# A change to a kernel

A Trainium2 kernel in raw Bass. Each change is traced through the code before it is run; then its result is given, and at the end why.

## The inputs

From the reference program:

~~~python
kernel_name = 'mk_perceiver_d1_seqx_r2_420c5b'
~~~

The reference program's inputs, by name, type and shape:

~~~text
x: float32 [8, 64, 512]
ctx_1024: float32 [8, 1601, 512]
L0_xattn_Wq: float32 [512, 512]
L0_xattn_Wk: float32 [512, 512]
L0_xattn_Wv: float32 [512, 512]
L0_xattn_gru_wih: float32 [1536, 512]
L0_xattn_gru_whh: float32 [1536, 512]
L0_xattn_gru_bih: float32 [1536]
L0_xattn_gru_bhh: float32 [1536]
L0_xattn_slot_norm_w: float32 [512]
L0_xattn_input_norm_w: float32 [512]
L0_attn_Wqkv: float32 [1536, 512]
L0_attn_bqkv: float32 [1536]
L0_attn_Wo: float32 [512, 512]
L0_attn_bo: float32 [512]
L0_ffn_router_w: float32 [512, 8]
L0_ffn_router_b: float32 [8]
L0_ffn_routed_w1: float32 [8, 512, 256]
L0_ffn_routed_w3: float32 [8, 512, 256]
L0_ffn_routed_w2: float32 [8, 256, 512]
L0_ffn_shared_w1: float32 [2, 512, 256]
L0_ffn_shared_w3: float32 [2, 512, 256]
L0_ffn_shared_w2: float32 [2, 256, 512]
~~~

## The kernel

This version passes the check below. Parts that the changes do not touch are left out, as marked.

~~~python
from contextlib import ExitStack
import concourse.bass as bass
from concourse import mybir
F32 = mybir.dt.float32
F16 = mybir.dt.float16
I32 = mybir.dt.int32
ALU = mybir.AluOpType
ACT = mybir.ActivationFunctionType
AX = mybir.AxisListType.X
P = 128
B, K, D, M = 8, 64, 512, 1601
DC = D // P
# ... lines 13 to 20 left out
ROWS = B * K
RT = ROWS // P
# ... lines 23 to 34 left out
NE, NS = 8, 2
# ... lines 36 to 38 left out
class Steps:
    def __init__(self, eng, sem):
        self.eng, self.sem, self.base, self.n = eng, sem, 0, 0
# ... lines 42 to 45 left out
    def after(self, n):
        self.eng.wait_ge(self.sem, self.base + n)
def rsqrt(dve, st, v, y, t):
    st.after(st(dve.tensor_scalar(y.bitcast(I32), v.bitcast(I32), -0.5, MAGIC, ALU.mult, ALU.add)))
    for _ in range(3):
        st.after(st(dve.tensor_tensor(t, y, y, ALU.mult)))
        st.after(st(dve.scalar_tensor_tensor(t, t, -0.5, v, ALU.mult, ALU.mult)))
        st.after(st(dve.scalar_tensor_tensor(y, t, 1.5, y, ALU.add, ALU.mult)))
# ... lines 54 to 61 left out
def normalise(dve, st, src, dst, mv, small, ready):
    var, rstd, tmp = (small[:, j] for j in range(3))
    st.after(st(dve.tensor_scalar(var, mv[:, :, 1], LN_EPS, None, ALU.add)))
    rsqrt(dve, st, var, rstd, tmp)
    for t in range(RT):
        dve.tensor_scalar(dst[:, t], src[:, t], mv[:, t, 0:1], rstd[:, t:t + 1], ALU.subtract,
                          ALU.mult).then_inc(ready, 1)
# ... lines 69 to 87 left out
def prepare_weights(nc, w, c, dram, slots, xr, big):
    sems = []
    with ExitStack() as ctx:
        def sb(name, shape, dt=F32):
            return ctx.enter_context(nc.sbuf_tensor(name, shape, dt))
        def sem(name):
            sems.append(nc.alloc_semaphore(name=name))
            return sems[-1]
        bank = ctx.enter_context(nc.psum_tensor("w_bank", [P, 8, 512], F32))
# ... lines 97 to 168 left out
        def _(pool):
# ... lines 170 to 175 left out
            pool.affine_select(out=c.ident32[:], in_=c.ident32[:], compare_op=ALU.not_equal, fill=1.0,
                               base=0, pattern=[[-1, P]], channel_multiplier=1).then_inc(consts_done, 1)
# ... lines 178 to 180 left out
        def _(act):
# ... lines 182 to 189 left out
            def folded_row(f):
                act.wait_ge(folded_f32, f + 1)
                act.copy(fold_dst(f, 0), f32row[:, f % 2]).then_inc(folded_hi, 1)
            for kind, k in order:
                if kind == "fold":
                    folded_row(k)
                    if k == TURN_X:
                        for t in range(RT):
                            act.wait_ge(xT_done, t + 1)
                            act.copy(slots[:, t].rearrange("p c r -> p (c r)"), bank[:, 2 + t % 2, :]).then_inc(h0_ready, 1)
# ... lines 200 to 211 left out
        def _(dve):
            st = Steps(dve, dve_done)
            def split_raw(j):
# ... lines 215 to 217 left out
                dve.scalar_tensor_tensor(lo, src, WS, hi, ALU.mult, ALU.subtract).then_inc(qkv_split, 1)
            def turned_block(t):
                dve.wait_ge(turned_hi, t + 1)
                dve.scalar_tensor_tensor(turn_dst(t, 1), turned_view(t), WS, turn_dst(t, 0), ALU.mult,
                                         ALU.subtract).then_inc(turned_lo, 1)
            def folded_row(f):
# ... lines 224 to 226 left out
                if f < DC:
                    dve.scalar_tensor_tensor(f32row[:, f % 2], bank[:, f % 2, :], w_slot[:, f:f + 1], w_in_row,
                                             ALU.mult, ALU.mult).then_inc(folded_f32, 1)
                else:
                    dc = (f - DC) % DC
                    dve.tensor_scalar(f32row[:, f % 2], bank[:, f % 2, :], w_in[:, dc:dc + 1], None,
                                      ALU.mult).then_inc(folded_f32, 1)
            def folded_low(f):
                dve.wait_ge(folded_hi, f + 1)
                dve.tensor_tensor(fold_dst(f, 1), f32row[:, f % 2], fold_dst(f, 0), ALU.subtract).then_inc(folded_lo, 1)
# ... lines 237 to 242 left out
            st(dve.tensor_scalar(vecs[:, 0:2 * DC], vecs[:, 0:2 * DC], 1.0 / WS, None, ALU.mult))
            st(dve.tensor_tensor(c.b_rz[:], bih[:, 0:8], bhh[:, 0:8], ALU.add))
# ... lines 245 to 308 left out
def slot_attention(nc, w, c, dram, slots, rows, big, e):
    with ExitStack() as ctx:
        def sb(name, shape, dt=F32):
            return ctx.enter_context(nc.sbuf_tensor(name, shape, dt))
        def sem(name):
            return ctx.enter_context(nc.semaphore(name))
# ... lines 315 to 376 left out
        def _(sp):
# ... lines 378 to 386 left out
            for n in range(NS):
# ... lines 388 to 390 left out
        def _(act):
            def slots_out(n, src):
                act.copy(hs[n][:, 0], src).then_inc(h_hi[n], 1)
                act.activation(hn_xn[n][:, 0:DC * K].rearrange("p (c k) -> p c k", c=DC), src,
                               ACT.Square).then_inc(h_sq[n], 1)
            def first_slots(pair, n):
                slots_out(n, whole(pair, n))
                act.copy(h[n][:], whole(pair, n)).then_inc(h_first[n], 1)
# ... lines 399 to 402 left out
            def tile_out(pair, n, t):
                act.wait_ge(tile_turned[n], pair * MT + t + 1)
                act.copy(ctxT[n][:, t].rearrange("p s c m -> p (s c m)").bitcast(F32),
                         score[n][:, t % 2 * 512:t % 2 * 512 + 512]).then_inc(turned_out[n], 1)
            def exponentials(n, step):
                act.wait_ge(shifted[n], step)
                act.activation(e32[n], e32[n], ACT.Exp, scale=SLOT_SCALE).then_inc(expd[n], 1)
            def attn_high(n, step):
                act.wait_ge(attn_f32[n], step)
                act.copy(attn[n][:, 0], e32[n]).then_inc(attn_hi[n], 1)
# ... lines 413 to 471 left out
        def _(dve):
            st = Steps(dve, dve_done)
            def slots_low(n, event, src):
                dve.wait_ge(h_hi[n], event)
                dve.tensor_tensor(hs[n][:, 1], src, hs[n][:, 0], ALU.subtract).then_inc(h_lo[n], 1)
            def norms(pair, n, a, b):
                dve.wait_ge(squares[n], pair * MT + b)
                st.after(st(dve.tensor_scalar(ssq[n][:, a:b], ssq[n][:, a:b], 1.0 / D, RMS_EPS, ALU.mult, ALU.add)))
                rsqrt(dve, st, ssq[n][:, a:b], rrow[n][:, a:b], rtmp[n][:, a:b])
            def low_tiles(pair, a, b):
                for t in range(a, b):
                    dve.wait_ge(tile_high, pair * MT + t + 1)
                    dve.scalar_tensor_tensor(ctxn[1][:, t, 1], raw(1, t), rrow[1][:, t:t + 1], ctxn[1][:, t, 0],
                                             ALU.mult, ALU.subtract).then_inc(tile_split[1], 1)
            def split_tiles(n, a, b):
                high = {}
                for t in range(a, b + 1):
                    if t < b:
                        high[t] = st(dve.tensor_scalar(ctxn[n][:, t, 0], raw(n, t), rrow[n][:, t:t + 1], None, ALU.mult))
                    if t > a:
                        st.after(high[t - 1])
                        dve.scalar_tensor_tensor(ctxn[n][:, t - 1, 1], raw(n, t - 1), rrow[n][:, t - 1:t],
                                                 ctxn[n][:, t - 1, 0], ALU.mult, ALU.subtract).then_inc(tile_split[n], 1)
            def q_out(n, step):
                v, y, t = (small[n][:, j] for j in range(3))
                dve.wait_ge(q_done[n], step)
                st.after(st(dve.tensor_scalar(v, score[n][:, 768:832], WS * WS / D, RMS_EPS * WS * WS, ALU.mult, ALU.add)))
                rsqrt(dve, st, v, y, t)
                st.after(st(dve.tensor_tensor(f32t[n][:], score[n][:, 512:768].rearrange("p (c k) -> p c k", c=DC),
                                              y.unsqueeze(1).to_broadcast([P, DC, K]), ALU.mult)))
                st.after(st(dve.tensor_copy(qs[n][:, 0], f32t[n][:])))
                dve.tensor_tensor(qs[n][:, 1], f32t[n][:], qs[n][:, 0], ALU.subtract).then_inc(q_split[n], 1)
            def softmax_shift(n, step):
                s = score[n][:, 0:MT * K].rearrange("p (t k) -> p t k", k=K)
                dve.wait_ge(scored[n], step)
                st.after(st(dve.tensor_reduce(rowmax[n][:], s, AX, ALU.max)))
                dve.tensor_tensor(e32[n], s, rowmax[n][:].unsqueeze(2).to_broadcast([P, MT, K]),
                                  ALU.subtract).then_inc(shifted[n], 1)
            def softmax_norm(n, step):
                dve.wait_ge(expd[n], step)
                st.after(st(dve.tensor_reduce(rowsum[n][:], e32[n], AX, ALU.add)))
                st.after(st(dve.reciprocal(rowsum[n][:], rowsum[n][:])))
                dve.scalar_tensor_tensor(e32[n], e32[n], AS, rowsum[n][:].unsqueeze(2).to_broadcast([P, MT, K]),
                                         ALU.mult, ALU.mult).then_inc(attn_f32[n], 1)
            def softmax_low(n, step):
                dve.wait_ge(attn_hi[n], step)
                dve.tensor_tensor(attn[n][:, 1], e32[n], attn[n][:, 0], ALU.subtract).then_inc(attn_lo[n], 1)
            def attn_sums(n, step):
                s = attn_sum[n]
                st.after(st(dve.tensor_reduce(s[:], e32[n][:, 0:MT - 1].rearrange("p t k -> p k t"), AX, ALU.add)))
                dve.tensor_tensor(s[0:TAIL], s[0:TAIL], e32[n][0:TAIL, MT - 1], ALU.add).then_inc(attn_summed[n], 1)
            def update_out(n, step):
                r = small[n][:, 0]
                dve.wait_ge(updated[n], step)
                st.after(st(dve.tensor_scalar(r, score[n][:, 256:320], RMS_EPS * AS, None, ALU.add)))
                st.after(st(dve.reciprocal(r, r)))
                st.after(st(dve.tensor_tensor(f32t[n][:], score[n][:, 0:256].rearrange("p (c k) -> p c k", c=DC),
                                              r.unsqueeze(1).to_broadcast([P, DC, K]), ALU.mult)))
                st.after(st(dve.tensor_copy(us[n][:, 0], f32t[n][:])))
                dve.tensor_tensor(us[n][:, 1], f32t[n][:], us[n][:, 0], ALU.subtract).then_inc(u_split[n], 1)
            def gates_in(n, step):
                dve.wait_ge(gated[n], step)
                for part, dst, bias in ((0, rz[n], c.b_rz), (1, hn_xn[n], c.b_n)):
                    ins = dve.scalar_tensor_tensor(dst.rearrange("p (c k) -> p c k", k=K),
                                                   gate[n][:, part, :].rearrange("p (c k) -> p c k", k=K), 1.0 / WS,
                                                   bias[:].unsqueeze(2).to_broadcast([P, 2 * DC, K]), ALU.mult, ALU.add)
                ins.then_inc(gates_f32[n], 1)
            def candidate(n, step):
                f = f32t[n][:].rearrange("p c k -> p (c k)")
                dve.wait_ge(rz_tanh[n], step)
                st.after(st(dve.scalar_tensor_tensor(f, rz[n][:, 0:256], 1.0, hn_xn[n][:, 0:256], ALU.add, ALU.mult)))
                dve.scalar_tensor_tensor(f, f, 0.5, hn_xn[n][:, 256:512], ALU.mult, ALU.add).then_inc(cand_sum[n], 1)
            def new_slots(n, step, dst):
                diff, z = (rz[n][:, a:a + 256].rearrange("p (c k) -> p c k", c=DC) for a in (0, 256))
                dve.wait_ge(cand_tanh[n], step)
                st.after(st(dve.tensor_tensor(diff, h[n][:], cand[n][:], ALU.subtract)))
                st.after(st(dve.scalar_tensor_tensor(diff, z, 1.0, diff, ALU.add, ALU.mult)))
                dve.scalar_tensor_tensor(dst, diff, 0.5, cand[n][:], ALU.mult, ALU.add).then_inc(h_new[n], 1)
            def pair_rounds(pair, has_next):
                st.base, st.n = MT + 2 * 11 + pair * PAIR_OWN, 0
# ... lines 552 to 622 left out
        def _(pe):
# ... lines 624 to 668 left out
            def update(step, n):
# ... lines 670 to 672 left out
                first = True
                for dc in range(DC):
                    for t in range(MT):
                        for a, b in split_passes(lambda i: ctxn[n][0:rows[t], t, i, dc * P:(dc + 1) * P],
                                                 lambda i: attn[n][0:rows[t], i, t]):
                            mm = pe.matmul(score[n][:, dc * K:(dc + 1) * K], a, b, start=first, stop=True,
                                           skip_group_check=True)
                            first = False
# ... lines 681 to 719 left out
def project_qkv(nc, c, dram, slots, rows, folded, wT, woT, big):
    with ExitStack() as ctx:
        def sb(name, shape, dt=F32):
            return ctx.enter_context(nc.sbuf_tensor(name, shape, dt))
        def sem(name):
            return ctx.enter_context(nc.semaphore("p_" + name))
        bank = ctx.enter_context(nc.psum_tensor("p_bank", [P, 8, 512], F32))
        xn = slots[:].rearrange("p t c r -> p t (c r)")
        xT = sb("p_xT", [P, 2, DC, ROWS], F16)
# ... lines 729 to 735 left out
        wo_in, b_in, h_rows, x_rows, xn_ready, x_turned, x_hi, x_lo, turned, turned_hi, turned_lo, \
            b_turned, b_out, projected, proj_out, moved, dve_done = (sem(n) for n in (
                "wo_in", "b_in", "h_rows", "x_rows", "xn_ready", "x_turned", "x_hi", "x_lo", "turned",
# ... lines 739 to 755 left out
        def _(act):
# ... lines 757 to 765 left out
            for t in range(RT):
                act.wait_ge(x_turned, t + 1)
                act.copy(xT[:, 0, :, t * P:(t + 1) * P], bank[:, t, :].rearrange("p (c r) -> p c r", c=DC)).then_inc(x_hi, 1)
# ... lines 769 to 775 left out
        def _(dve):
            st = Steps(dve, dve_done)
            dve.wait_ge(big.x_in, 16)
            for t in range(RT):
                dve.wait_ge(h_rows, t + 1)
                dve.tensor_tensor(rows[:, t], bank[:, t, :], rows[:, t], ALU.add).then_inc(x_rows, 1)
            dve.wait_ge(x_rows, RT)
            layernorm(dve, st, rows, xn, stats, mv, small, xn_ready)
            def turned_low(j):
                dve.wait_ge(turned_hi, j + 1)
                dve.scalar_tensor_tensor(turned_dst(j, 1), bank[:, 4 + j % 4, :].rearrange("p (c g) -> p c g", c=DC),
                                         WS, turned_dst(j, 0), ALU.mult, ALU.subtract).then_inc(turned_lo, 1)
            for j in range(AHEAD):
                turned_low(j)
            for t in range(RT):
                dve.wait_ge(x_hi, t + 1)
                dve.tensor_tensor(xT[:, 1, :, t * P:(t + 1) * P], bank[:, t, :].rearrange("p (c r) -> p c r", c=DC),
                                  xT[:, 0, :, t * P:(t + 1) * P], ALU.subtract).then_inc(x_lo, 1)
# ... lines 794 to 798 left out
        def _(pe):
# ... lines 800 to 820 left out
            pe.wait_ge(x_lo, RT)
# ... lines 822 to 824 left out
            for j in range(NJ):
# ... lines 826 to 830 left out
                for dc in range(DC):
                    for a, b in split_passes(lambda i: wT[:, i, dc, j * P:(j + 1) * P], lambda i: xT[:, i, dc, :]):
# ... lines 833 to 835 left out
def head_attention(nc, c, dram, slots, rows, folded, woT, big, ex):
    qT, kT, vT = folded
    with ExitStack() as ctx:
        def sb(name, shape, dt=F32):
            return ctx.enter_context(nc.sbuf_tensor(name, shape, dt))
        def sem(name):
            return ctx.enter_context(nc.semaphore("t_" + name))
# ... lines 843 to 845 left out
        yb = ctx.enter_context(nc.psum_tensor("t_y", [P, 512], F32))
# ... lines 847 to 880 left out
        def _(act):
            def side_by_side(src, k):
                return src[:, :, 64 * k:64 * k + 64].rearrange("e c (m r) -> e m c r", r=4)
            def q_block(k):
                if k >= 2:
                    act.wait_ge(scored, k - 1)
                act.copy(q_heads[:, k % 2].rearrange("e m (c r) -> e m c r", r=4), side_by_side(qT, k)).then_inc(q_ready, 1)
            def v_block(k):
                if k >= 2:
                    act.wait_ge(v_turned, k - 1)
                act.copy(v_heads[:, k % 2].rearrange("e g (h c r) -> e (g h) c r", h=2, r=4),
                         side_by_side(vT, k)).then_inc(v_ready, 1)
            def v_in(k):
# ... lines 894 to 896 left out
                act.copy(v[:, k % 2].rearrange("p g e -> p (g e)"), vb[:, 0:GB * HD]).then_inc(v_out, 1)
            def probs_turned(k):
                for j in range(2):
# ... lines 900 to 902 left out
                    act.copy(pT[:, k % 2, 4 * j:4 * j + 4, :].rearrange("p g q -> p (g q)"), probT[:, j, :]).then_inc(pT_out, 1)
            def vals_high(t):
                act.wait_ge(moved[t], 64)
                act.copy(valsS[:, 0, :, t * P:(t + 1) * P], valsT[:, :, t * P:(t + 1) * P]).then_inc(vals_hi, 1)
            def exponentials(k):
                act.wait_ge(shifted, k + 1)
                ek = e[:, k % 2].rearrange("p g k -> p (g k)")
                act.activation(ek, ek, ACT.Exp, scale=HEAD_SCALE).then_inc(expd, 1)
# ... lines 911 to 929 left out
        def _(dve):
            st = Steps(dve, dve_done)
            def add_bo():
                dve.wait_ge(bo_in, 16)
                for t in range(RT):
                    dve.tensor_tensor(rows[:, t], rows[:, t], bo_row[:], ALU.add).then_inc(bo_added, 1)
            def shift(k):
                s = score[:, k % 2, :].rearrange("p (g k) -> p g k", k=64)
                dve.wait_ge(scored, k + 1)
                st.after(st(dve.tensor_reduce(stat[:, k % 2, 0], s, AX, ALU.max)))
                dve.tensor_tensor(e[:, k % 2], s, stat[:, k % 2, 0].unsqueeze(2).to_broadcast([P, GB, 64]),
                                  ALU.subtract).then_inc(shifted, 1)
            def norm(k):
                dve.wait_ge(expd, k + 1)
                total = stat[:, k % 2, 1]
                st.after(st(dve.tensor_reduce(total, e[:, k % 2], AX, ALU.add)))
                st.after(st(dve.reciprocal(total, total)))
# ... lines 947 to 950 left out
                for g in range(2):
                    half = slice(64 * g, 64 * g + 64)
                    ins = dve.tensor_tensor(prob[half, k % 2, :, half], e[half, k % 2],
                                            total[half].unsqueeze(2).to_broadcast([64, GB, 64]), ALU.mult)
# ... lines 955 to 961 left out
            def vals_low(t):
                dve.wait_ge(vals_hi, t + 1)
                dve.tensor_tensor(valsS[:, 1, :, t * P:(t + 1) * P], valsT[:, :, t * P:(t + 1) * P],
                                  valsS[:, 0, :, t * P:(t + 1) * P], ALU.subtract).then_inc(vals_lo, 1)
            def add_y(t):
                dve.wait_ge(y_done, t + 1)
                dve.wait_ge(bo_added, RT)
                dve.scalar_tensor_tensor(rows[:, t], yb[:], 1.0 / WS, rows[:, t], ALU.mult, ALU.add).then_inc(y_out, 1)
# ... lines 970 to 990 left out
        def _(pe):
# ... lines 992 to 1026 left out
            def project(t):
# ... lines 1028 to 1031 left out
                for dc in range(DC):
                    for a, b in split_passes(lambda i: valsS[:, i, dc, t * P:(t + 1) * P], lambda i: woT[:, i, dc, :]):
                        mm = pe.matmul(yb[:], a, b, start=(n == 0), stop=(n == 3 * DC - 1))
# ... lines 1035 to 1054 left out
    eng.dma_start(e.raw[:, slot, 2].rearrange("p (c n) -> p c n", c=src.shape[1]), src).then_inc(e.w2_in[slot], 16)
def experts(nc, c, dram, rows, out, e):
    with ExitStack() as ctx:
        def sb(name, shape, dt=F32):
            return ctx.enter_context(nc.sbuf_tensor(name, shape, dt))
        def sem(name):
            return ctx.enter_context(nc.semaphore("e_" + name))
        yb = ctx.enter_context(nc.psum_tensor("e_y", [P, RT, D], F32))
        hid = ctx.enter_context(nc.psum_tensor("e_hid", [P, 2, HH, ROWS], F32))
        xn = sb("e_xn", [P, RT, D])
        xT = sb("e_xT", [P, DC, ROWS])
        xs = sb("e_xs", [P, 2, DC, ROWS], F16)
        small = sb("e_small", [P, 3, RT])
        rw = sb("e_rw", [P, DC, NE])
        rb_row = sb("e_rb_row", [P, NE])
        rank = sb("e_rank", [P, NE])
        lg = sb("e_lg", [P, RT, NE])
        key = sb("e_key", [P, RT, NE])
        pick1 = sb("e_pick1", [P, RT, NE])
        pick2 = sb("e_pick2", [P, RT, NE])
        rest = sb("e_rest", [P, RT, NE])
        col = sb("e_col", [P, 4, RT])
        gT = sb("e_gT", [NE, 2, ROWS], F16)
        sel = sb("e_sel", [NE, NE, P], F16)
        gate_row = sb("e_gate_row", [P, NE, ROWS])
        raw = e.raw
        ws = sb("e_ws", [P, 2, 2, 3, 1024], F16)
        th = sb("e_th", [P, HH * ROWS])
        gs = sb("e_gs", [P, 2, 2, HH, ROWS], F16)
        x_ready, x_turned, x_out, x_hi, x_lo, r_in, routed, router_out, gexp_in, gexp_out, gates_out, g_turned, gT_hi, gT_lo, \
            spread, spread_out, w13_hi, w13_lo, w2_hi, w2_lo, hid_done, tanhd, hid_read, g_f32, g_hi, g_lo, y_done, y_last, y_out, o_out, \
            consts, dve_done = (sem(n) for n in (
                "x_ready", "x_turned", "x_out", "x_hi", "x_lo", "r_in", "routed", "router_out", "gexp_in", "gexp_out",
                "gates_out", "g_turned", "gT_hi", "gT_lo", "spread", "spread_out", "w13_hi", "w13_lo", "w2_hi", "w2_lo", "hid_done", "tanhd",
                "hid_read", "g_f32", "g_hi", "g_lo", "y_done", "y_last", "y_out", "o_out", "consts", "dve_done"))
        def experts_in_turn(eng, base, body):
            for n in range(NS):
                body(n, 0, n % 2, n, False)
            with eng.Fori(0, NE // 2 - 1) as i:
                base(i)
                for u in range(2):
                    body(NS + 2 * i + u, i + 1, u, 2 * i + u, True)
            base(NE // 2 - 1)
            for u in range(2):
                body(NS + NE - 2 + u, NE // 2, u, NE - 2 + u, True)
        def left(n, ahead):
            return not isinstance(n, int) or n + ahead < NS + NE
        block = ctx.enter_context(nc.Block())
        @block.sync
        def _(sp):
            sp.dma_start(rw[:], dram.router_w.rearrange("(c p) n -> p c n", p=P)).then_inc(r_in, 16)
            sp.dma_start(rb_row[:], dram.router_b.partition_broadcast(P)).then_inc(r_in, 16)
            with sp.Fori(0, NE // 2) as i:
                for u in range(2):
                    n = NS + 2 * i + u
                    sp.wait_ge(w13_lo, n - 1)
                    load_w13(sp, dram.routed, 2 * i + u, e, u)
                    sp.wait_ge(w2_lo, n - 1)
                    load_w2(sp, dram.routed, 2 * i + u, e, u)
            for t in range(RT):
                sp.wait_ge(y_out, t + 1)
                sp.dma_start(out.rearrange("b k d -> (b k) d")[t * P:(t + 1) * P, :], rows[:, t]).then_inc(o_out, 16)
            sp.wait_ge(o_out, 16 * RT)
        @block.gpsimd
        def _(pool):
            for n in range(NE):
                pool.memset(rank[:, n:n + 1], float(NE - n)).then_inc(consts, 1)
        @block.scalar
        def _(act):
            def high_w13(n, turn, slot):
                act.wait_ge(e.w13_in[slot], (turn + 1) * 32)
                if not isinstance(n, int) or n >= 2:
                    act.wait_ge(hid_done, n - 1)
                act.activation(ws[:, slot, 0, 0:2], raw[:, slot, 0:2], ACT.Copy, scale=WS).then_inc(w13_hi, 1)
            def high_w2(n, turn, slot):
                act.wait_ge(e.w2_in[slot], (turn + 1) * 16)
                if not isinstance(n, int) or n >= 2:
                    act.wait_ge(y_done, n - 1)
                act.activation(ws[:, slot, 0, 2], raw[:, slot, 2], ACT.Copy, scale=WS).then_inc(w2_hi, 1)
            high_w13(0, 0, 0)
# ... lines 1135 to 1146 stand in the diff
                               scale=0.5 / (WS * WS)).then_inc(spread_out, 1)
            def expert(n, turn, slot, ex, is_routed):
                act.wait_ge(hid_done, n + 1)
# ... lines 1150 to 1156 stand in the diff
                        gates_spread(m)
                act.wait_ge(g_f32, n + 1)
# ... lines 1159 to 1164 stand in the diff
        @block.vector
        def _(dve):
            st = Steps(dve, dve_done)
            normalise(dve, st, rows, xn, e.mv, small, x_ready)
            def low_w13(n, slot):
                dve.wait_ge(w13_hi, n + 1)
                dve.scalar_tensor_tensor(ws[:, slot, 1, 0:2], raw[:, slot, 0:2], WS, ws[:, slot, 0, 0:2], ALU.mult,
                                         ALU.subtract).then_inc(w13_lo, 1)
            def low_w2(n, slot):
                dve.wait_ge(w2_hi, n + 1)
# ... lines 1175 to 1215 stand in the diff
                    dve.tensor_tensor(th[:], th[:], h3, ALU.mult).then_inc(hid_read, 1)
                    dve.wait_ge(hid_read, n + 1)
                    gr = gate_row[:, bass.ds(ex, 1)].rearrange("p a t -> p (a t)").unsqueeze(1).to_broadcast([P, HH, ROWS])
                    dve.tensor_tensor(th[:].rearrange("p (c t) -> p c t", c=HH), th[:].rearrange("p (c t) -> p c t", c=HH),
                                      gr, ALU.mult).then_inc(g_f32, 1)
                else:
                    dve.scalar_tensor_tensor(th[:], th[:], 0.5 * GS / (WS * WS), h3, ALU.mult, ALU.mult).then_inc(hid_read, 1)
                    dve.wait_ge(hid_read, n + 1)
                    dve.nop().then_inc(g_f32, 1)
                if left(n, 1):
                    low_w2(n + 1, 1 - slot)
# ... lines 1227 to 1236 stand in the diff
                dve.scalar_tensor_tensor(rows[:, t], yb[:, t, :], 1.0 / (WS * GS), rows[:, t], ALU.mult,
                                         ALU.add).then_inc(y_out, 1)
        @block.tensor
        def _(pe):
            for t in range(RT):
                pe.wait_ge(x_ready, t + 1)
# ... lines 1243 to 1255 stand in the diff
                if not (isinstance(n, int) and n == 0):
                    pe.wait_ge(hid_read, n)
                for j in range(2):
                    for hc in range(HH):
                        k = 0
                        for dc in range(DC):
                            at = dc * HH * P + hc * P
                            for a, b in split_passes(lambda i: ws[:, slot, i, j, at:at + P], lambda i: xs[:, i, dc, :]):
                                mm = pe.matmul(hid[:, j, hc, :], a, b, start=(k == 0), stop=(k == 3 * DC - 1))
                                k += 1
                mm.then_inc(hid_done, 1)
            def down(n, slot, first, last):
                pe.wait_ge(w2_hi, n + 1)
                pe.wait_ge(w2_lo, n + 1)
                pe.wait_ge(g_hi, n + 1)
                pe.wait_ge(g_lo, n + 1)
                for t in range(RT):
                    k = 0
                    for hc in range(HH):
                        for a, b in split_passes(lambda i: gs[:, slot, i, hc, t * P:(t + 1) * P],
                                                 lambda i: ws[:, slot, i, 2, hc * D:(hc + 1) * D]):
                            mm = pe.matmul(yb[:, t, :], a, b, start=(first and k == 0), stop=(last and k == 5),
                                           skip_group_check=True)
                            k += 1
                    if last:
# ... lines 1281 to 1289 stand in the diff
            mm.then_inc(g_turned, 1)
            pe.wait_ge(gT_lo, 1)
            def spread_gates(n):
                if n >= RT:
                    pe.wait_ge(spread_out, n - RT + 1)
                for i in range(2):
                    mm = pe.matmul(yb[:, (n + 2) % RT, :], sel[:, n, :], gT[:, i], start=(i == 0), stop=(i == 1))
# ... lines 1297 to 1303 stand in the diff
                for u in range(2):
                    n = NS + 2 * i + u
                    hidden(n, u)
                    down(n - 1, (u + 1) % 2, False, False)
            down(NS + NE - 1, 1, False, True)
class Named:
    pass
def perceiver_kernel(nc, x, ctx_1024, Wq, Wk, Wv, gru_wih, gru_whh, gru_bih, gru_bhh, slot_norm_w, input_norm_w,
                     Wqkv, bqkv, Wo, bo, router_w, router_b, routed_w1, routed_w3, routed_w2,
                     shared_w1, shared_w3, shared_w2, out):
    dram = Named()
    dram.x, dram.ctx, dram.Wq, dram.Wk, dram.Wv = x, ctx_1024, Wq, Wk, Wv
    dram.gru_wih, dram.gru_whh, dram.gru_bih, dram.gru_bhh = gru_wih, gru_whh, gru_bih, gru_bhh
    dram.slot_norm_w, dram.input_norm_w = slot_norm_w, input_norm_w
    dram.Wqkv, dram.bqkv, dram.Wo, dram.bo = Wqkv, bqkv, Wo, bo
    dram.router_w, dram.router_b = router_w, router_b
    dram.routed, dram.shared = (routed_w1, routed_w3, routed_w2), (shared_w1, shared_w3, shared_w2)
    with ExitStack() as ctx:
        def sb(name, shape, dt):
            return ctx.enter_context(nc.sbuf_tensor(name, shape, dt))
        def sem(name):
            return ctx.enter_context(nc.semaphore(name))
        c = Named()
        c.ident32, c.ident16 = sb("ident32", [P, P], F32), sb("ident16", [P, P], F16)
        c.ones32, c.ones16 = sb("ones32", [P, P], F32), sb("ones16", [P, P], F16)
        c.b_rz, c.b_n = sb("b_rz", [P, 2 * DC], F32), sb("b_n", [P, 2 * DC], F32)
        slots = sb("slots", [P, RT, DC, P], F32)
        rows = sb("rows", [P, RT, D], F32)
        big = Named()
        big.ctxT = [sb(f"ctxT{n}", [P, MT, 2, DC, P], F16) for n in range(2)]
        big.tail = [sb(f"tail{n}", [P, D], F32) for n in range(2)]
        big.ctx_in = [[sem(f"ctx_in{g}_{n}") for n in range(2)] for g in range(2)]
        big.ssq = [sb(f"ssq{n}", [P, MT], F32) for n in range(2)]
        big.squares = [sem(f"squares{n}") for n in range(2)]
        big.wqkv_in = sem("wqkv_in")
        big.x_in = sem("x_again_in")
        e = Named()
        e.raw = words(big.ctxT[1])[:, 0:6 * 1024].rearrange("p (s j n) -> p s j n", s=2, j=3)
        e.stats = sb("e_stats", [P, RT, 6], F32)
        e.mv = sb("e_mv", [P, RT, 2], F32)
        e.w13_in = [sem(f"w13_in{slot}") for slot in range(2)]
        e.w2_in = [sem(f"w2_in{slot}") for slot in range(2)]
        with ExitStack() as inner:
            w = Named()
            w.A = inner.enter_context(nc.sbuf_tensor("A", [P, 2, DC, D], F16))
            w.Bt = inner.enter_context(nc.sbuf_tensor("Bt", [P, 2, DC, G3], F16))
            w.whhT = inner.enter_context(nc.sbuf_tensor("whhT", [P, 2, DC, G3], F16))
            prepare_weights(nc, w, c, dram, slots, rows, big)
            slot_attention(nc, w, c, dram, slots, rows, big, e)
        with ExitStack() as inner:
            folded = [inner.enter_context(nc.sbuf_tensor(name, [P, HC, ROWS], F32)) for name in ("qT", "kT", "vT")]
            wqkvT = folded[2][:].rearrange("p c t -> p (c t)").bitcast(F16)[:, 0:2 * DC * G3]\
                .rearrange("p (s c g) -> p s c g", s=2, c=DC)
            folded = [f[0:HD] for f in folded]
            woT = inner.enter_context(nc.sbuf_tensor("woT", [P, 2, DC, D], F16))
            project_qkv(nc, c, dram, slots, rows, folded, wqkvT, woT, big)
            head_attention(nc, c, dram, slots, rows, folded, woT, big, e)
        experts(nc, c, dram, rows, out, e)
_INS = ['x', 'ctx_1024', 'L0_xattn_Wq', 'L0_xattn_Wk', 'L0_xattn_Wv', 'L0_xattn_gru_wih', 'L0_xattn_gru_whh',
        'L0_xattn_gru_bih', 'L0_xattn_gru_bhh', 'L0_xattn_slot_norm_w', 'L0_xattn_input_norm_w', 'L0_attn_Wqkv',
        'L0_attn_bqkv', 'L0_attn_Wo', 'L0_attn_bo', 'L0_ffn_router_w', 'L0_ffn_router_b', 'L0_ffn_routed_w1',
        'L0_ffn_routed_w3', 'L0_ffn_routed_w2', 'L0_ffn_shared_w1', 'L0_ffn_shared_w3', 'L0_ffn_shared_w2']
_OUTS = [((8, 64, 512), 'float32')]
def kernel(**inputs):
    import numpy as _np
    import concourse.bacc as _bacc
    from concourse import mybir as _mybir
    from concourse.bass_utils import run_bass_kernel_spmd as _run
    nc = _bacc.Bacc("TRN2", target_bir_lowering=False, num_devices=1)
    arrays, args = {}, []
    for name in _INS:
        a = _np.ascontiguousarray(inputs[name])
        arrays[f"in_{name}_dram"] = a
        args.append(nc.dram_tensor(f"in_{name}_dram", a.shape, _mybir.dt.from_np(a.dtype), kind="ExternalInput").ap())
    for i, (shape, dtype) in enumerate(_OUTS):
        dt = _mybir.dt.from_np(_np.dtype(dtype))
        args.append(nc.dram_tensor(f"out_{i}_dram", shape, dt, kind="ExternalOutput").ap())
    perceiver_kernel(nc, *args)
    r = _run(nc, [arrays], core_ids=[0])
    got = tuple(r.results[0][f"out_{i}_dram"] for i in range(len(_OUTS)))
    return got[0]
~~~

## The check

Each version is built for the chip and then run in the instruction-level simulator with its race detector on. The run must end, and the outputs must be finite and agree with the reference within bounds. A version can fail by a data race, a semaphore race, a deadlock, NaN or inf, wrong values, a read of memory that it has not written, or a refusal by the build. The simulator fills memory that was never written with NaN and refuses most reads of bytes that still belong to an earlier tile.

## Change 1, to the kernel above

~~~diff
--- before.py
+++ after.py
@@ -1135,12 +1135,10 @@
             high_w2(0, 0, 0)
             for t in range(RT):
                 act.wait_ge(x_turned, t + 1)
+                act.copy(xs[:, 0, :, t * P:(t + 1) * P], yb[:, t, :].rearrange("p (c r) -> p c r", c=DC)).then_inc(x_hi, 1)
+            for t in range(RT):
                 act.copy(xT[:, :, t * P:(t + 1) * P], yb[:, t, :].rearrange("p (c r) -> p c r", c=DC)).then_inc(x_out, 1)
-            act.wait_ge(x_out, RT)
-            act.copy(xs[:, 0], xT[:]).then_inc(x_hi, 1)
             high_w13(1, 0, 1)
-            act.wait_ge(gexp_in, 1)
-            act.activation(lg[:], lg[:], ACT.Exp).then_inc(gexp_out, 1)
             def gates_spread(n):
                 act.wait_ge(spread, n + 1)
                 act.activation(gate_row[:, n], yb[:, (n + 2) % RT, :], ACT.Copy,
@@ -1150,7 +1148,7 @@
                 if not isinstance(n, int) or n >= 1:
                     act.wait_ge(g_lo, n)
                 act.activation(th[:], hid[:, 0].rearrange("p c t -> p (c t)"), ACT.Tanh, scale=0.5 / WS).then_inc(tanhd, 1)
-                if isinstance(n, int) and n == 0:
+                if isinstance(n, int) and n == 1:
                     act.wait_ge(g_turned, 1)
                     act.activation(gT[:, 0], yb[0:NE, 1, :], ACT.Copy, scale=GS).then_inc(gT_hi, 1)
                     for m in range(NE):
@@ -1159,6 +1157,9 @@
                 act.copy(gs[:, slot, 0], th[:].rearrange("p (c t) -> p c t", c=HH)).then_inc(g_hi, 1)
                 if left(n, 1):
                     high_w2(n + 1, turn + slot, 1 - slot)
+                if isinstance(n, int) and n == 0:
+                    act.wait_ge(gexp_in, 1)
+                    act.activation(lg[:], lg[:], ACT.Exp).then_inc(gexp_out, 1)
                 if left(n, 2):
                     high_w13(n + 2, turn + 1, slot)
             experts_in_turn(act, lambda i: None, expert)
@@ -1175,41 +1176,43 @@
                 dve.scalar_tensor_tensor(ws[:, slot, 1, 2], raw[:, slot, 2], WS, ws[:, slot, 0, 2], ALU.mult,
                                          ALU.subtract).then_inc(w2_lo, 1)
             low_w13(0, 0)
-            dve.wait_ge(x_hi, 1)
-            dve.tensor_tensor(xs[:, 1], xT[:], xs[:, 0], ALU.subtract).then_inc(x_lo, 1)
+            for t in range(RT):
+                dve.wait_ge(x_hi, t + 1)
+                dve.tensor_tensor(xs[:, 1, :, t * P:(t + 1) * P], yb[:, t, :].rearrange("p (c r) -> p c r", c=DC),
+                                  xs[:, 0, :, t * P:(t + 1) * P], ALU.subtract).then_inc(x_lo, 1)
+            low_w13(1, 1)
+            low_w2(0, 0)
             st(dve.tensor_copy(sel[:], c.ident32[0:NE, 0:NE].unsqueeze(2).to_broadcast([NE, NE, P])))
-            dve.wait_ge(r_in, 32)
-            dve.wait_ge(routed, 1)
-            dve.wait_ge(consts, NE)
             def wide(a):
                 return a.unsqueeze(2).to_broadcast([P, RT, NE])
             ranks = rank[:].unsqueeze(1).to_broadcast([P, RT, NE])
-            st.after(st(dve.tensor_tensor(lg[:], yb[:, 0, 0:RT * NE].rearrange("p (t n) -> p t n", n=NE),
-                                          rb_row[:].unsqueeze(1).to_broadcast([P, RT, NE]), ALU.add)))
             def first_largest(values, largest, pick):
                 st.after(st(dve.tensor_reduce(largest, values, AX, ALU.max)))
                 st.after(st(dve.tensor_tensor(key[:], values, wide(largest), ALU.is_equal)))
                 st.after(st(dve.tensor_tensor(key[:], key[:], ranks, ALU.mult)))
                 st.after(st(dve.tensor_reduce(col[:, 3], key[:], AX, ALU.max)))
                 st.after(st(dve.tensor_tensor(pick, key[:], wide(col[:, 3]), ALU.is_equal)))
-            first_largest(lg[:], col[:, 0], pick1[:])
-            st.after(st(dve.scalar_tensor_tensor(rest[:], pick1[:], -1e30, lg[:], ALU.mult, ALU.add)))
-            first_largest(rest[:], col[:, 1], pick2[:])
-            st.after(st(dve.tensor_tensor(pick1[:], pick1[:], pick2[:], ALU.add)))
-            dve.tensor_tensor(lg[:], lg[:], wide(col[:, 0]), ALU.subtract).then_inc(gexp_in, 1)
-            dve.wait_ge(gexp_out, 1)
-            st.after(st(dve.tensor_tensor(lg[:], lg[:], pick1[:], ALU.mult)))
-            st.after(st(dve.tensor_reduce(col[:, 2], lg[:], AX, ALU.add)))
-            st.after(st(dve.reciprocal(col[:, 2], col[:, 2])))
-            dve.tensor_tensor(lg[:], lg[:], wide(col[:, 2]), ALU.mult).then_inc(gates_out, 1)
-            low_w13(1, 1)
-            low_w2(0, 0)
-            before = st.n
+            def gates():
+                dve.wait_ge(r_in, 32)
+                dve.wait_ge(routed, 1)
+                dve.wait_ge(consts, NE)
+                st.after(st(dve.tensor_tensor(lg[:], yb[:, 0, 0:RT * NE].rearrange("p (t n) -> p t n", n=NE),
+                                              rb_row[:].unsqueeze(1).to_broadcast([P, RT, NE]), ALU.add)))
+                first_largest(lg[:], col[:, 0], pick1[:])
+                st.after(st(dve.scalar_tensor_tensor(rest[:], pick1[:], -1e30, lg[:], ALU.mult, ALU.add)))
+                first_largest(rest[:], col[:, 1], pick2[:])
+                st.after(st(dve.tensor_tensor(pick1[:], pick1[:], pick2[:], ALU.add)))
+                dve.tensor_tensor(lg[:], lg[:], wide(col[:, 0]), ALU.subtract).then_inc(gexp_in, 1)
+                dve.wait_ge(gexp_out, 1)
+                st.after(st(dve.tensor_tensor(lg[:], lg[:], pick1[:], ALU.mult)))
+                st.after(st(dve.tensor_reduce(col[:, 2], lg[:], AX, ALU.add)))
+                st.after(st(dve.reciprocal(col[:, 2], col[:, 2])))
+                dve.tensor_tensor(lg[:], lg[:], wide(col[:, 2]), ALU.mult).then_inc(gates_out, 1)
             def expert(n, turn, slot, ex, is_routed):
                 dve.wait_ge(tanhd, n + 1)
                 h1, h3 = (hid[:, j].rearrange("p c t -> p (c t)") for j in range(2))
                 st.after(st(dve.scalar_tensor_tensor(th[:], th[:], 1.0, h1, ALU.add, ALU.mult)))
-                if isinstance(n, int) and n == 0:
+                if isinstance(n, int) and n == 1:
                     dve.wait_ge(gT_hi, 1)
                     dve.scalar_tensor_tensor(gT[:, 1], yb[0:NE, 1, :], GS, gT[:, 0], ALU.mult, ALU.subtract).then_inc(gT_lo, 1)
                 if is_routed:
@@ -1227,10 +1230,15 @@
                 dve.wait_ge(g_hi, n + 1)
                 dve.tensor_tensor(gs[:, slot, 1], th[:].rearrange("p (c t) -> p c t", c=HH), gs[:, slot, 0],
                                   ALU.subtract).then_inc(g_lo, 1)
+                if isinstance(n, int) and n == 0:
+                    gates()
                 if left(n, 2):
                     low_w13(n + 2, slot)
+            first = []
             def between(i):
-                st.base, st.n = before + NS + 2 * i, 0
+                if not first:
+                    first.append(st.n)
+                st.base, st.n = first[0] + 2 * i, 0
             experts_in_turn(dve, between, expert)
             for t in range(RT):
                 dve.wait_ge(y_last, t + 1)
@@ -1243,13 +1251,6 @@
                 for dc in range(DC):
                     mm = pe.transpose(yb[:, t, dc * P:(dc + 1) * P], xn[:, t, dc * P:(dc + 1) * P], c.ident32[:])
                 mm.then_inc(x_turned, 1)
-            pe.wait_ge(x_out, RT)
-            pe.wait_ge(r_in, 32)
-            for t in range(RT):
-                for dc in range(DC):
-                    mm = pe.matmul(yb[:, 0, t * NE:(t + 1) * NE], xT[:, dc, t * P:(t + 1) * P], rw[:, dc],
-                                   start=(dc == 0), stop=(dc == DC - 1))
-            mm.then_inc(routed, 1)
             def hidden(n, slot):
                 pe.wait_ge(w13_hi, n + 1)
                 pe.wait_ge(w13_lo, n + 1)
@@ -1281,9 +1282,17 @@
                         mm.then_inc(y_last, 1)
                 if not last:
                     mm.then_inc(y_done, 1)
-            pe.wait_ge(x_hi, 1)
-            pe.wait_ge(x_lo, 1)
+            pe.wait_ge(x_hi, RT)
+            pe.wait_ge(x_lo, RT)
             hidden(0, 0)
+            pe.wait_ge(x_out, RT)
+            pe.wait_ge(r_in, 32)
+            for t in range(RT):
+                for dc in range(DC):
+                    mm = pe.matmul(yb[:, 0, t * NE:(t + 1) * NE], xT[:, dc, t * P:(t + 1) * P], rw[:, dc],
+                                   start=(dc == 0), stop=(dc == DC - 1))
+            mm.then_inc(routed, 1)
+            hidden(1, 1)
             pe.wait_ge(gates_out, 1)
             for t in range(RT):
                 mm = pe.transpose(yb[0:NE, 1, t * P:(t + 1) * P], lg[:, t], c.ident32[:])
@@ -1297,7 +1306,6 @@
                 mm.then_inc(spread, 1)
             for n in range(NE):
                 spread_gates(n)
-            hidden(1, 1)
             pe.wait_ge(spread_out, NE)
             down(0, 0, True, False)
             with pe.Fori(0, NE // 2) as i:
~~~

### Trace

1. Hunks in order.
- ACT prologue: `xs[:, 0]` is copied straight from `yb` bank t (`x_hi`, one count per t). A second loop copies `xT` from the same banks (`x_out`). The `x_out` self-wait and the early Exp go.
- ACT expert: the `gT`/spread block moves from n == 0 to n == 1, and the Exp on `lg` goes to the end of expert 0.
- DVE prologue: `xs[:, 1]` is computed per t from `yb`. `low_w13(1, 1)` and `low_w2(0, 0)` move up, and the router arithmetic becomes `gates()`.
- DVE expert: the `gT` low half moves to n == 1, `gates()` is called at the end of expert 0, and `between` takes its base from `first`.
- PE: the router matmuls move behind `hidden(0, 0)`, and `hidden(1, 1)` moves before the `gates_out` wait. The `x_hi` and `x_lo` waits become RT.

2. Shapes. ROWS = 512 and RT = 4, so `yb` [P, 4, 512] F32 fills four banks of 2 KiB, one per t. `hid` has the other tensor's banks. The new ACT copy reads `yb[:, t, :]` as [P, 4, 128] F32 and writes `xs[:, 0, :, t*128:...]` F16 in SBUF, which is legal. The new DVE `tensor_tensor` has one PSUM input and one SBUF input; the Trainium skill's PSUM page allows at most one from PSUM, so this is legal too.

3. First written, then read? `x_turned` t+1 follows the four transposes into bank t, and ACT waits for it before copying bank t. DVE waits `x_hi` t+1, so `xs[:, 0]` of that t exists and the transposes are complete by transitivity. For t = 0, 2, 3 the counts are 1, 3, 4. PE waits `x_hi` 4 and `x_lo` 4 before `hidden(0, 0)`. `xs` is complete there.

4. The removed `act.wait_ge(x_out, RT)` guarded ACT's read of `xT`. That read is gone. The only reader left is the router matmul, behind `pe.wait_ge(x_out, RT)`.

5. Is bank 0 overwritten while still being read? The router matmul writes `yb[:, 0, 0:32]`. Before it PE has passed `x_lo` 4 (all DVE reads done) and `x_out` 4 (all ACT reads done). No read is left open, so write-after-read is closed for all four banks, and the later transposes and spreads inherit it.

6. Do two engines use one bank unordered? ACT's second loop reads `yb[:, t, :]` into `xT` after four `x_hi` copies. DVE reads the same bank after `x_hi` t+1. Nothing orders the two: DVE at t = 0 may coincide with ACT's `xT` copy at t = 0. Both are reads, so the bytes cannot depend on order in a memory model. The PSUM page, however, says that ScalarE-read with VectorE-read on one bank and quadrant raises `PSUM_COLLISION` on silicon. This one stays open on the chip. Whether a simulator's race detector reports two reads is not shown by any printed line.

7. Do the printed passing lines hold another unordered read pair? In `project_qkv` ACT copies `bank[:, t, :]` and DVE follows behind `x_hi`. In the expert body DVE follows ACT's Tanh behind `tanhd`. Both are ordered, so they give no precedent either way.

8. Deadlock, prologue. ACT runs `high_w13(0)`, `high_w2(0)`, four `x_hi`, four `x_out`, `high_w13(1, 0, 1)`. None of these waits on DVE except through PE's `x_turned`, which needs only `x_ready`. DVE does `low_w13(0)` (`w13_hi` 1), four `x_lo`, `low_w13(1, 1)` (`w13_hi` 2) and `low_w2(0, 0)` (`w2_hi` 1); each is supplied. The shared-weight loads stand in left-out lines that the change does not touch.

9. Deadlock, expert 0. PE finishes `hidden(0)`, so `hid_done` = 1. ACT does the Tanh, then waits `g_f32` 1. DVE passes `tanhd` 1, does its products, raises `hid_read` 1 and `g_f32` 1, then waits `w2_hi` 2 in `low_w2(1, 1)`. ACT raises `g_hi` 1, then `high_w2(1, ...)` gives `w2_hi` 2, then it waits `gexp_in`. DVE passes `g_hi`, raises `g_lo` 1 and enters `gates()`. `routed` comes from PE after `hidden(0)` and needs no gate. `gexp_in`, Exp, `gexp_out` and `gates_out` follow. ACT goes on to `high_w13(2, 1, 0)`, which needs `w13_in[0]` at 64; SP's load waits `w13_lo` 1, already met. There is no cycle.

10. PE meanwhile. `hidden(1, 1)` needs `w13_hi` 2, `w13_lo` 2 and `hid_read` 1, all available without `gates_out`. `hid` is rewritten only after `hid_read` 1, which follows `tanhd` 1, so both ACT's and DVE's reads are finished.

11. Expert 1. PE waits `gates_out`, transposes `lg` into `yb[0:NE, 1]` and raises `g_turned`. ACT has passed `hid_done` 2 and `g_lo` 1, does the Tanh, then reads bank 1 and raises `gT_hi`. DVE, past `tanhd` 2, waits `gT_hi` and raises `gT_lo`. PE spreads n = 0 into bank 2, 1 into 3, 2 into 0 and 3 into 1. Bank 1's readers finished before `gT_lo`, and bank 0's before `gates_out`. From n = 4 `spread_out` n-3 guards each bank. ACT drains all eight before `g_f32` 2, which DVE raises after `gT_lo` without needing PE.

12. First `down`. `down(0)` waits `spread_out` 8, then starts over `yb`. ACT's `high_w2(2, 1, 0)` in expert 1 waits `y_done` 1, given by `down(0)`. That needs `w2_lo` 1, `g_hi` 1 and `g_lo` 1, all past. DVE's `low_w2(2, 0)` waits `w2_hi` 3 before `g_hi` 2, but ACT raises `g_hi` 2 before `high_w2(2)`. This order runs on.

13. Step counts. In the old code `before` was taken after the gates and NS was added, one `st` per expert. Now `gates()` steps fall inside expert 0, so a `before` taken ahead of the experts would miss them, and `before + NS` would fall short of the total. `first.append(st.n)` is taken at the first `between`, after both static experts, with base 0 still in force, so it is the full total. The loop has i = 0, 1, 2 with two steps each; the tail calls `between(3)`, base `first[0] + 6`, equal to the six steps done. The counts match.

14. `sel` is written by an `st` without an immediate wait. The next `st.after`, in expert 0, has a higher cumulative count and covers it, and PE reads `sel` only after `gT_lo`. `gate_row` is first read in expert 2, behind `tanhd` 3, which ACT issues after the spreads. `lg` passes DVE, ACT, DVE, PE by `gexp_in`, `gexp_out`, `gates_out`.

15. Values: `xs` low is the F32 transpose minus its F16 high part, the same subtraction as from `xT`, which was a copy of it. The router still uses `xT`.

16. Weighing. Waits, counts, overwrites and values all close. The riskiest new access is ACT's `xT` read of `yb[:, t, :]` beside DVE's `x_lo` read of the same bank. No line orders them with each other; the overwrite after them is closed by `pe.wait_ge(x_lo, RT)` and `pe.wait_ge(x_out, RT)`. As two reads carry no data hazard, a pass is the likelier forecast; a bank-conflict report is the one real alternative.

Verdict before the run: it passes the check (chance of passing: 66 in 100).

### Result

The version failed with a data race.

~~~text
PsumBankConflict: PSUM bank conflict (core 0): Activation READ(e_y) and the earlier DVE READ(e_y) both use PSUM bank 0, partitions 0-31, and nothing orders them: the earlier instruction is DVE instruction #1364 and engine Activation is only synchronized with DVE instructions through #1362.
Prior Instruction I-12857 : DVE TensorTensor wait:S[e_x_hi]>=1 out=[dt.float16@e_xs_set+2048:[[4096, 128], [512, 4], [1, 128]]] in=[dt.float32@e_y_set:[[2048, 128], [1, 512]], dt.float16@e_xs_set:[[4096, 128], [512, 4], [1, 128]]] op=AluOpType.subtract  update:S[e_x_lo]++1
Current Instruction I-12720 : ACT TensorCopy out=[dt.float32@e_xT_set:[[2048, 128], [512, 4], [1, 128]]] in=[dt.float32@e_y_set:[[2048, 128], [1, 512]]]  update:S[e_x_out]++1
~~~

## Trying a fix

Step 6 found it: Activation's `xT` copy (I-12720) and DVE's `xs` low subtract (I-12857, DVE #1364, raising `x_lo`) read `e_y` bank 0 unordered. Activation knows DVE only through #1362. The second loop must wait for `x_lo` t+1.

~~~diff
--- before.py
+++ after.py
@@ -1138,4 +1138,5 @@
                 act.copy(xs[:, 0, :, t * P:(t + 1) * P], yb[:, t, :].rearrange("p (c r) -> p c r", c=DC)).then_inc(x_hi, 1)
             for t in range(RT):
+                act.wait_ge(x_lo, t + 1)
                 act.copy(xT[:, :, t * P:(t + 1) * P], yb[:, t, :].rearrange("p (c r) -> p c r", c=DC)).then_inc(x_out, 1)
             high_w13(1, 0, 1)
~~~

Each `xT` copy now follows DVE's read of the same bank; DVE's next read uses another bank. No cycle arises: DVE needs only `w13_hi` 1 and the `x_hi` counts, all raised earlier by ACT. Counts, space and values stay unchanged. The other printed ACT and DVE reads of one bank are ordered by `gT_hi` or `tanhd`. A pass is likely; the remaining risk is a later fault in the moved router work that this stop hid. Chance of passing: 88 in 100.

The patched version passed the check.

The pass confirms that waiting for `x_lo` t+1 cures the fault in the check; the patched version was not run on a chip. Each `xT` copy, and what ACT does behind it, now comes after DVE's read of the same bank. The forecast's "are ordered by `gT_hi` or `tanhd`" is too narrow: `x_hi` orders such reads in `project_qkv`, as step 7 says. No other place to mend shows in the printed lines.

## Why change 1 failed

The deciding rule is in the Trainium skill's PSUM page, and the check enforces it: two engines may not use one bank and quadrant at once, reads against reads included. Before the change DVE subtracted from `xT` in SBUF, so only ACT read these banks there. The outputs on a chip could be harmed: on trn2 the page measured that colliding readers mostly get wrong data, if the accesses overlap in time.

The trace in hindsight. Step 6 found the exact pair and quoted the page's rule, then left it open because no printed line showed what the detector reports. The check runs with a race detector on, and the page calls ScalarE-read with VectorE-read on one bank and quadrant a collision; together these made a failure the better forecast. Step 16 then said "As two reads carry no data hazard", which contradicts the page. Its "Waits, counts, overwrites and values all close" is false as well, since the wait between the two readers was missing.

Step 5 is right about the later overwrite, which is all it claims; `x_lo` and `x_out` order PE after both readers, not the readers with each other.

Step 7 proved nothing either way, as it said. Step 8's no-deadlock result agrees with the patched version, where the wait that ACT gains needs only `low_w13(0, 0)` and the `x_hi` counts ahead of it.

To carry over. When a change adds or moves an engine's access of PSUM, list the accesses of the same bank and quadrant by the other engines and require that each such pair be ordered, two reads included.
